# A change to a kernel

A Trainium2 kernel in raw Bass. Each change is traced through the code before it is run; then its result is given, and at the end why.

## The inputs

The reference program's inputs, by name, type and shape:

~~~text
L0_attn_x: float32 [16, 256, 128]
L0_attn_ln_g: float32 [128]
L0_attn_ln_b: float32 [128]
L0_attn_w_qkv: float32 [1024, 128]
L0_attn_w_out: float32 [128, 512]
L0_ffn_router_w: float32 [128, 8]
L0_ffn_router_b: float32 [8]
L0_ffn_sw1: float32 [128, 256]
L0_ffn_sb1: float32 [256]
L0_ffn_sw2: float32 [256, 128]
L0_ffn_sb2: float32 [128]
L0_ffn_rw1: float32 [8, 128, 256]
L0_ffn_rb1: float32 [8, 256]
L0_ffn_rw2: float32 [8, 256, 128]
L0_ffn_rb2: float32 [8, 128]
L1_attn_ln_w: float32 [128]
L1_attn_ln_b: float32 [128]
L1_attn_uv_w: float32 [640, 128]
L1_attn_uv_b: float32 [640]
L1_attn_gamma: float32 [2, 128]
L1_attn_beta: float32 [2, 128]
L1_attn_w: float32 [127]
L1_attn_o_w: float32 [128, 256]
L1_attn_o_b: float32 [128]
L1_ffn_gate_w: float32 [32, 128]
L1_ffn_gate_bias: float32 [32]
L1_ffn_expert_gate: float32 [32, 64, 128]
L1_ffn_expert_up: float32 [32, 64, 128]
L1_ffn_expert_down: float32 [32, 128, 64]
L1_ffn_shared_gate: float32 [128, 128]
L1_ffn_shared_up: float32 [128, 128]
L1_ffn_shared_down: float32 [128, 128]
~~~

## The kernel

This version passes the check below. Parts that the changes do not touch are left out, as marked.

~~~python
from contextlib import ExitStack
import numpy as np
import concourse.bass as bass
from concourse import mybir
F32 = mybir.dt.float32
F32R = mybir.dt.float32r
BF16 = mybir.dt.bfloat16
ALU = mybir.AluOpType
ACT = mybir.ActivationFunctionType
AX_X = mybir.AxisListType.X
P = 128
SEQS, SEQ, D = 16, 256, 128
G = 2
TOK = G * SEQ
TILES = TOK // P
STEPS = SEQS // G
LAST = STEPS - 1
HEADS, DH, WINDOW = 8, 64, 128
PAIRS = HEADS // 2
UNITS = PAIRS * G
E0, HID0 = 8, 256
# ... lines 22 to 24 left out
GE = 256
RING = 4
EPS = 1e-5
MASKED = -3.0e38
# ... lines 29 to 35 left out
class Event:
    def __init__(self, sem, per_step, unit=1):
        self.sem, self.per_step, self.unit = sem, per_step, unit
    @property
    def one(self):
        return self.sem, self.unit
    def at(self, s, i=None):
        done = s * self.per_step + (self.per_step if i is None else i + 1)
        return self.sem, done * self.unit
class Chain:
    def __init__(self, sem):
        self.sem, self.count = sem, 0
    def one(self):
        self.count += 1
        return self.sem, 1
    def last(self):
        return self.sem, self.count
class Waits:
    def __init__(self, engine):
        self.engine, self.met = engine, {}
    def wait_ge(self, sem, value):
        if value > self.met.get(sem, 0):
            self.met[sem] = value
            self.engine.wait_ge(sem, value)
def two_layers(nc, A, out):
    pe, act, dve, pool, sp = nc.tensor, nc.scalar, nc.vector, nc.gpsimd, nc.sync
    with ExitStack() as ctx:
        def sb(name, shape, dt=F32):
            return ctx.enter_context(nc.sbuf_tensor(name, shape, dt))
        def semaphore(name):
            return ctx.enter_context(nc.semaphore("s_" + name))
        def event(name, per_step=1, unit=1):
            return Event(semaphore(name), per_step, unit)
# ... lines 69 to 75 left out
        wide = sb("wide", [P, PAIRS, TOK])
# ... lines 77 to 94 left out
        wo1 = weight("wo1", [P, 2, D])
        sd = weight("sd", [P, P])
        ed = weight("ed", [P, CH1, D])
        relb = weight("relb", [P, 2, SEQ], bass.AP(tensor=A["wext"].tensor, offset=0,
                                                   ap=[[1, P], [P, 2], [1, SEQ]]))
        tri = weight("tri", [P, E0, E0], A["tri"].partition_broadcast(P))
        rw0 = sb("rw0", [P, 2, E0], F32R)
        wqk, wv = sb("wqk", [P, 2, HEADS * DH], F32R), sb("wv", [P, 2, HEADS * DH], F32R)
        uvw = sb("uvw", [P, 2, 5 * P], F32R)
        sgu = sb("sgu", [P, 2, 2, P], F32R)
# ... lines 105 to 112 stand in the diff
        y1r = sb("y1r", [P, TILES, D])
        y0r = sb("y0r", [P, TILES, D])
        stats = sb("stats", [P, 2, TILES, 6])
        mv = sb("mv", [P, 2, TILES, 2])
        ve = sb("ve", [P, 2, 2, TILES])
        rstd = sb("rstd", [P, 2, 2, TILES])
        shift = sb("shift", [P, 2, 2, TILES])
        yc = [sb("yc0", [P, 2, TOK], F32R), sb("yc1", [P, 2, TOK], F32R)]
        zc = sb("zc", [P, 2, TOK], F32R)
        lg0 = sb("lg0", [P, TILES, E0])
# ... lines 123 to 132 left out
        qr = sb("qr", [P, PAIRS, TOK])
        kr = sb("kr", [P, PAIRS, TOK])
        vr = sb("vr", [P, TILES, HEADS, DH])
        nmax = sb("nmax", [P, 3, 4])
        pw = sb("pw", [P, 2, 4, SEQ])
# ... lines 138 to 142 left out
        hid = pw[:, :, :, :].rearrange("p r (a b) k -> p (r a) (b k)", b=2)
# ... lines 144 to 169 left out
        kk = [(pw[:, 0, :, :] if s else qks[:, :, :].rearrange("p a (b k) -> p (a b) k", k=SEQ)).rearrange(
            "p (g j) k -> p g j k", g=G) for s in range(STEPS)]
        qa1, qs1 = qka, qks
        vrow = [rtmp[:, g, :].rearrange("p (b e) -> p b e", e=GE) for g in range(G)]
        gu = sb("gu", [P, 2, TOK])
        y1f = [pw[:, 1, 2:4, :].rearrange("p a k -> p (a k)") if s else gu[:, 0, :] for s in range(STEPS)]
# ... lines 176 to 179 left out
        ps = ctx.enter_context(nc.psum_tensor("ps", [P, 8, 512], F32))
# ... lines 181 to 183 left out
        def bank(k):
            return ps[:, k, :]
        SCORE_RING = (2, 3, 4, 5, 6)
        VALUE_BANK = 1
        TURN_BANKS = (0, 7)
# ... lines 189 to 192 left out
        def score_bank(u, par):
            return SCORE_RING[(2 * u + par) % 5]
        def pt_of(u):
            return pt2 if u % 3 == 2 else pt[:, u % 3, :, :]
        def affine(s, i):
            return qa1[:, i, :] if s else bank((6, 2)[i])
        def columns0(s):
            return yc[0 if s == 0 else 1]
        def columns1(s):
            return yc[1 if s == LAST else 0]
        LOADED = {n: semaphore("w_" + n) for n in weights}
        X = [event("x_even", 1, 16), event("x_odd", 1, 16)]
        OUT = event("out", 1, 16)
        SCRATCH0, SCRATCH1, SCRATCH2 = (event(n, 1, 16) for n in ("scratch0", "scratch1", "scratch2"))
# ... lines 207 to 213 stand in the diff
        Y0_TURNED, Z0_TURNED, Y1_TURNED, Z1_TURNED = (event(n) for n in (
            "y0_turned", "z0_turned", "y1_turned", "z1_turned"))
        Y0_HIGH, Y0_LOW, Y1_COLS, Y1_HIGH, Y1_LOW = (event(n) for n in (
            "y0_high", "y0_low", "y1_cols", "y1_high", "y1_low"))
        Z0_HIGH, Z0_COLS, Z0_LOW, Z1_HIGH, Z1_COLS, Z1_LOW = (event(n) for n in (
            "z0_high", "z0_cols", "z0_low", "z1_high", "z1_cols", "z1_low"))
        WQK_SPLIT, WV_SPLIT, UVW_SPLIT = event("wqk_split"), event("wv_split"), event("uvw_split")
        PROJECTED, SWAPPED, STRAIGHT, TURNED_K, TURNED_Q, ROPED_K, ROPED = (event(n, PAIRS) for n in (
            "projected", "swapped", "straight", "turned_k", "turned_q", "roped_k", "roped"))
        VALUES, VALUE_ROWS = event("values", TILES), event("value_rows", TILES)
        SCORES, MAXIMA, INVERTED, WEIGHED = (event(n, UNITS) for n in (
            "scores", "maxima", "inverted", "weighed"))
        OUT_COLS = event("out_cols", PAIRS)
        EXPS, TRANSPOSED, PT = (event(n, 2 * UNITS) for n in ("exps", "transposed", "pt"))
        DEN_TURNED, DEN_COPIED, NORMALISED = event("den_turned"), event("den_copied"), event("normalised", PAIRS)
        LOGITS0, LOGITS0_ROWS, LOGITS0_LESS, EXP0, WEIGHTS0, WEIGHTS0_TURNED, WT0 = (event(n) for n in (
            "logits0", "logits0_rows", "logits0_less", "exp0", "weights0", "weights0_turned", "wt0"))
        UP0, GELU, DOWN0 = (event(n, 2 * (E0 + 1)) for n in ("up0", "gelu", "down0"))
        WEIGHTED0, ADDED0 = event("weighted0", E0), event("added0", E0 - 2)
        ATTENTION_OUT, JOINED0 = event("attention_out"), event("joined0")
        LAY0, ROWS0, X1, X1S = event("lay0"), event("rows0"), event("x1"), event("x1s")
        LOGITS1, TANH1, WEIGHTS1, WEIGHTS1_TURNED, WT1 = (
            event(n) for n in ("logits1", "tanh1", "weights1", "weights1_turned", "wt1"))
        UV, UV_SILU, AFFINE, SWAPPED1, TURNED1, ROPED1 = (event(n, k) for n, k in (
            ("uv", 3), ("uv_silu", 3), ("affine", 2), ("swapped1", 2), ("turned1", 2), ("roped1", 2)))
        V1, V1_BIASED, V1_SILU, QK1, KERNEL1, KV1, GATED = (event(n, 2) for n in (
            "v1", "v1_biased", "v1_silu", "qk1", "kernel1", "kv1", "gated"))
        GATE, SILU, UP, HH_WEIGHED, DOWN = (event(n, CH1 + 1) for n in (
            "gate", "silu", "up", "hh_weighed", "down"))
        HH_POOL, HH_DVE = event("hh_pool", CH1 - 2), event("hh_dve", 2)
        GATED_OUT, LAY1, ROWS1, OUT_ROWS = event("gated_out"), event("lay1"), event("rows1"), event("out_rows")
        HIGH, LOW = event("high"), event("low", 13)
# ... lines 246 to 256 left out
        def seqs(ap):
            return ap.rearrange("p (g t) -> p g t", g=G)
        def table(rope, i):
            return spread(rope[:, i, :], [(0, G), (1, SEQ)])
        first_loads = ["cols", "wqk", "wv", "rope0", "rw0", "gw", "w1"]
        load_order = first_loads + [n for n in weights if n not in first_loads]
        def load(engine, name):
            t, src = weights[name]
            engine.dma_start(t[tuple(slice(None) for _ in t.shape)], src).then_inc(LOADED[name], 16)
        staged = [("sgu", 0)] + [(n, c) for n in ("eg", "eu") for c in range(0, CH1, 4)]
        SPLIT_RW0, SPLIT_W1, SPLIT_STAGED = 0, 1, 4
        def staging(n):
            name, c = staged[n]
            chunks = 2 if name == "sgu" else 4
            half = gu[:, n % 2, :].rearrange("p (c k) -> p c k", k=P)[:, 0:chunks, :]
            src = A["sgu"] if name == "sgu" else A[name][:, c:c + 4, :]
            parts = [sgu[:, part, :, :] if name == "sgu" else {"eg": eg, "eu": eu}[name][:, part, c:c + 4, :]
                     for part in range(2)]
            return half, src, parts
        def sp_program():
            w = Waits(sp)
            sp.dma_start(xin[:, 0, :, :], A["x"][0]).then_inc(*X[0].one)
            for n, name in enumerate(load_order):
# ... lines 280 to 282 left out
            def stage(n):
                if n >= 2:
                    w.wait_ge(*LOW.at(0, SPLIT_STAGED + n - 2))
                half, src, _ = staging(n)
                sp.dma_start(half, src).then_inc(STAGED[n % 2], 16)
# ... lines 288 to 312 left out
            def weights_layer1(s, n):
# ... lines 314 to 324 left out
                for par in range(2):
                    src = bass.AP(tensor=scratch1.tensor, offset=(4 * n + par) * TOK,
                                  ap=[[0, 64], [2 * TOK, 2], [1, TOK]])
                    sp.dma_start(wb[64 * par:64 * par + 64, 2 * k:2 * k + 2, :], src).then_inc(WB[k], 16)
            def denominators(s):
# ... lines 330 to 341 left out
                for par in range(2):
                    src = bass.AP(tensor=scratch2.tensor, offset=par * TOK,
                                  ap=[[0, 64], [2 * TOK, PAIRS], [1, TOK]])
                    sp.dma_start(wide[64 * par:64 * par + 64, :, :], src).then_inc(*DEN_WIDE.one)
# ... lines 346 to 380 left out
        def pe_program():
            w = Waits(pe)
            freed = {}
            def take(k):
                if k in freed:
                    w.wait_ge(*freed[k])
            def turn_rows(src, k, done, emptied):
                take(k)
                for t in range(TILES):
                    m = pe.transpose(bank(k)[:, t * P:(t + 1) * P], src[:, t, :], ident[:, :])
                m.then_inc(*done.one)
                freed[k] = emptied
# ... lines 393 to 408 left out
            def project(s, p, k):
                w.wait_ge(*WQK_SPLIT.at(0))
                w.wait_ge(*Z0_HIGH.at(s))
                take(k)
                for part in range(2):
                    pe.matmul(bank(k), wqk[:, part, p * P:(p + 1) * P], zc[:, 0, :], start=part == 0, stop=False)
                w.wait_ge(*Z0_LOW.at(s))
                pe.matmul(bank(k), wqk[:, 0, p * P:(p + 1) * P], zc[:, 1, :],
                          start=False, stop=True).then_inc(*PROJECTED.one)
                freed[k] = (ROPED if s else STRAIGHT).at(s, p)
            def values(s, t, k):
                w.wait_ge(*WV_SPLIT.at(0))
                take(k)
                for part in range(2):
                    pe.matmul(bank(k), zc[:, 0, t * P:(t + 1) * P], wv[:, part, :], start=part == 0, stop=False)
# ... lines 424 to 437 stand in the diff
                    for par, b in enumerate(banks):
                        rows = slice(64 * par, 64 * par + 64)
                        q0 = g * SEQ + qt * P
                        m = pe.matmul(ps[:, b, qt * SEQ:(qt + 1) * SEQ], qr[rows, p, q0:q0 + P],
                                      kr[rows, p, g * SEQ:(g + 1) * SEQ], start=False, stop=True,
                                      skip_group_check=True)
                m.then_inc(*SCORES.one)
                for par, b in enumerate(banks):
                    freed[b] = EXPS.at(s, 2 * u + par)
            def turn(s, u, par):
                k = TURN_BANKS[par]
                w.wait_ge(*EXPS.at(s, 2 * u + par))
                take(k)
                for j in range(4):
                    kt, qt = j // 2, j % 2
                    m = pe.transpose(bank(k)[:, j * P:(j + 1) * P],
# ... lines 454 to 459 stand in the diff
                w.wait_ge(*VALUE_ROWS.at(s, 2 * g + 1))
                if g == 0:
                    take(b)
                for kt in range(2):
                    for par in range(2):
                        m = pe.matmul(bank(b)[64 * par:64 * par + 64, g * SEQ:(g + 1) * SEQ],
                                      vr[:, 2 * g + kt, 2 * p + par, :],
                                      pt_of(u)[:, 4 * par + 2 * kt:4 * par + 2 * kt + 2, :].rearrange(
                                          "p q k -> p (q k)"), start=kt == 0, stop=kt == 1)
                m.then_inc(*WEIGHED.one)
                freed[b] = OUT_COLS.at(s, p)
            def weigh_pair(s, p):
                for g in range(G):
                    weigh(s, G * p + g)
            def turn_denominators(s, k):
                w.wait_ge(*INVERTED.at(s))
                take(k)
                for t in range(TILES):
                    m = pe.transpose(bank(k)[0:HEADS, t * P:(t + 1) * P], rden[:, t, :], ident[:, :])
                m.then_inc(*DEN_TURNED.one)
                freed[k] = DEN_COPIED.at(s)
            def logits0(s, k):
                w.wait_ge(*Y0_LOW.at(s))
                w.wait_ge(*LOW.at(0, SPLIT_RW0))
                take(k)
                for t in range(TILES):
                    c, rows = 2 * E0 * t, slice(t * P, (t + 1) * P)
                    pe.matmul(bank(k)[:, c:c + 2 * E0], columns0(s)[:, 0, rows],
                              rw0[:, :, :].rearrange("p a e -> p (a e)"), start=True, stop=False,
                              skip_group_check=True)
                    m = pe.matmul(bank(k)[:, c:c + E0], columns0(s)[:, 1, rows], rw0[:, 0, :],
                                  start=False, stop=True, skip_group_check=True)
                m.then_inc(*LOGITS0.one)
                freed[k] = LOGITS0_ROWS.at(s)
            def turn_weights0(s, k):
                w.wait_ge(*WEIGHTS0.at(s))
                take(k)
                for t in range(TILES):
                    m = pe.transpose(bank(k)[0:E0, t * P:(t + 1) * P], wr0[:, :, t], ident[:, :])
                m.then_inc(*WEIGHTS0_TURNED.one)
                freed[k] = WT0.at(s)
            def up0(s, e):
                for c in range(2):
                    up0_half(s, e, c)
            def up0_half(s, e, c):
                w.wait_ge(*LOW.at(0, SPLIT_W1 + 2))
                w.wait_ge(*Y0_LOW.at(s))
                n = 2 * place0(e) + c
                k = UPS0[n % 2]
                take(k)
                long_product(k, w1[:, 0, e, c * P:(c + 1) * P], w1[:, 1, e, c * P:(c + 1) * P],
                             columns0(s)).then_inc(*UP0.one)
                freed[k] = GELU.at(s, n)
            def down0(s, e):
                w.wait_ge(LOADED["w2"], 16)
                k = ACC if e == E0 else DOWNS0[e % 2]
                for c in range(2):
                    n = 2 * place0(e) + c
                    w.wait_ge(*GELU.at(s, n))
                    if c == 0:
                        take(k)
                    pe.matmul(bank(k), w2[:, e, c, :], hid[:, n % 4, :], start=c == 0,
                              stop=c == 1 and e < E0).then_inc(*DOWN0.one)
                freed[k] = JOINED0.at(s) if e == E0 else WEIGHTED0.at(s, e)
# ... lines 524 to 529 left out
            def rows0(s, k):
                w.wait_ge(*LAY0.at(s))
                take(k)
                for t in range(TILES):
                    m = pe.transpose(bank(k)[:, t * P:(t + 1) * P], lay[:, t * P:(t + 1) * P], ident[:, :])
                m.then_inc(*ROWS0.one)
                freed[k] = X1.at(s)
            def rows1(s, k):
                w.wait_ge(*LAY1.at(s))
                take(k)
                for t in range(TILES):
                    m = pe.transpose(bank(k)[:, t * P:(t + 1) * P], lay[:, t * P:(t + 1) * P], ident[:, :])
                m.then_inc(*ROWS1.one)
                freed[k] = OUT_ROWS.at(s)
            def logits1(s, k):
                w.wait_ge(LOADED["gw"], 16)
                w.wait_ge(*Y1_COLS.at(s))
                take(k)
# ... lines 548 to 551 left out
                freed[k] = TANH1.at(s)
            def turn_weights1(s, k):
                w.wait_ge(*WEIGHTS1.at(s))
                take(k)
                for t in range(TILES):
                    m = pe.transpose(bank(k)[0:E1, t * P:(t + 1) * P], wr1[:, t, :], ident[:, :])
                m.then_inc(*WEIGHTS1_TURNED.one)
                freed[k] = WT1.at(s)
            def uv(s, c, i, k):
                w.wait_ge(*UVW_SPLIT.at(0))
                w.wait_ge(*Z1_LOW.at(s))
                take(k)
                for part in range(2):
                    pe.matmul(bank(k), uvw[:, part, c * P:(c + 1) * P], zc[:, 0, :], start=part == 0, stop=False)
                pe.matmul(bank(k), uvw[:, 0, c * P:(c + 1) * P], zc[:, 1, :],
                          start=False, stop=True).then_inc(*UV.one)
                freed[k] = UV_SILU.at(s, i)
            def v1(s, h, k):
                take(k)
                for t in range(2):
                    tt = 2 * h + t
                    half, rows = bank(k)[:, t * GE:(t + 1) * GE], slice(tt * P, (tt + 1) * P)
                    pe.matmul(half, zc[:, 0, rows], uvw[:, 0, 3 * P:5 * P], start=True, stop=False)
                    pe.matmul(half, zc[:, 0, rows], uvw[:, 1, 3 * P:5 * P], start=False, stop=False)
                    m = pe.matmul(half, zc[:, 1, rows], uvw[:, 0, 3 * P:5 * P], start=False, stop=True)
                m.then_inc(*V1.one)
                freed[k] = V1_BIASED.at(s, h)
            def qk1(s, g, k):
                w.wait_ge(*ROPED1.at(s, 1))
                take(k)
# ... lines 582 to 586 left out
                freed[k] = KERNEL1.at(s, g)
            def kv1(s, g, k):
                w.wait_ge(*KERNEL1.at(s, g))
                w.wait_ge(*V1_SILU.at(s, 1))
                take(k)
# ... lines 592 to 597 left out
                freed[k] = GATED.at(s, g)
            def up1(s, c):
# ... lines 600 to 602 left out
                gate, upw = [[sgu[:, part, n, :] if c < 0 else m[:, part, c, :] for part in range(2)]
                             for n, m in enumerate((eg, eu))]
                take(bg)
                long_product(bg, *gate, columns1(s)).then_inc(*GATE.one)
                freed[bg] = SILU.at(s, c + 1)
                take(bu)
                long_product(bu, *upw, columns1(s)).then_inc(*UP.one)
                freed[bu] = HH_WEIGHED.at(s, c + 1)
            def down1(s, c):
# ... lines 612 to 614 left out
                if c < 0:
                    take(ACC)
                pe.matmul(bank(ACC), sd[:, :] if c < 0 else ed[:, c, :], hh[(c + 1) % len(hh)], start=c < 0,
                          stop=c == CH1 - 1).then_inc(*DOWN.one)
                freed[ACC] = LAY1.at(s)
            def gated_out(s):
                w.wait_ge(LOADED["wo1"], 16)
                w.wait_ge(*GATED.at(s, 1))
                for ec in range(2):
                    m = pe.matmul(bank(ACC), wo1[:, ec, :], gu[:, ec, :], start=False, stop=False)
                m.then_inc(*GATED_OUT.one)
            def attention(s):
                first, second = s == 0, s == 1
                if first:
# ... lines 629 to 650 stand in the diff
                    if u == 4 and second:
                        turn_z1(0, score_bank(4, 1))
                    if u == 5 and second:
                        uv(0, 2, 0, 3)
# ... lines 655 to 663 stand in the diff
                    uv(0, 1, 2, 0)
                    up0(s, E0)
                else:
                    up0_half(s, 0, 0)
                if s > 1:
                    weigh_pair(s, PAIRS - 1)
                else:
                    weigh(s, 7)
                turn_denominators(s, 6)
                if second:
                    up0_half(s, 0, 0)
                up0_half(s, 0, 1)
            def experts0(s):
# ... lines 677 to 716 left out
                if s == 0:
                    scores(n, 0)
                down0(s, 7)
                if s == 0:
                    scores(n, 1)
# ... lines 722 to 756 left out
            def experts1(s):
# ... lines 758 to 804 left out
                if more:
                    scores(n, 0)
# ... lines 807 to 810 left out
                if more:
                    scores(n, 1)
                down1(x, 15)
                if not more:
                    rows1(x, 1)
            w.wait_ge(*CONSTANTS.at(0))
            w.wait_ge(*SHORT_IDENT.at(0))
# ... lines 818 to 823 left out
            for t, k in enumerate((4, 5, 4, 5)):
# ... lines 825 to 843 left out
            rows1(LAST, 4)
        def act_program():
            w = Waits(act)
            for n, name in enumerate(load_order):
# ... lines 848 to 851 left out
            def affine_cols(k, g, b, high, done):
                w.wait_ge(LOADED["cols"], 16)
                for dst, e in ((zc[:, 0, :], high), (bank(k), done)):
                    act.activation(dst, bank(k), ACT.Identity, bias=cols[:, b:b + 1],
# ... lines 856 to 875 left out
            def value_rows(s, t, k):
                w.wait_ge(*VALUES.at(s, t))
                w.wait_ge(*WEIGHED.at(s - 1))
                copy(vr[:, t, :, 0:DH], bank(k).rearrange("p (h d) -> p h d", d=DH), VALUE_ROWS)
            def exps(s, u, par):
                w.wait_ge(*MAXIMA.at(s, u))
                w.wait_ge(*(INVERTED.at(s, u - 3) if u >= 3 else INVERTED.at(s - 1)))
                if u >= 2:
                    w.wait_ge(*TRANSPOSED.at(s, 2 * (u - 2) + par))
                elif s == 1:
                    w.wait_ge(*DOWN0.at(0))
                for qt in range(2):
                    j = 2 * par + qt
                    m = act.activation(
                        pw[:, u % 2, j, :], ps[:, score_bank(u, par), qt * SEQ:(qt + 1) * SEQ], ACT.Exp,
                        bias=nmax[:, u % 3, j:j + 1], scale=1.0, accum_out=den[:, u % 3, j:j + 1])
                m.then_inc(*EXPS.one)
            def pt_copy(s, u, par):
                w.wait_ge(*TRANSPOSED.at(s, 2 * u + par))
                act.activation(pt_of(u)[:, 4 * par:4 * par + 4, :].rearrange("p a q -> p (a q)"),
                               bank(TURN_BANKS[par]), ACT.Copy).then_inc(*PT.one)
            def out_cols(s, p):
                w.wait_ge(*WEIGHED.at(s, G * p + G - 1))
                if p == PAIRS - 1 and s > 1:
# ... lines 900 to 913 left out
            def gelu_half(s, e, c):
                n = 2 * place0(e) + c
                w.wait_ge(*UP0.at(s, n))
                if n < 4:
                    w.wait_ge(*TRANSPOSED.at(s, 2 * 6 + n))
# ... lines 919 to 923 left out
            def lay1(s):
                w.wait_ge(*DOWN.at(s))
                act.activation(lay[:, :], bank(ACC), ACT.Identity, bias=cols[:, C_OB:C_OB + 1],
                               scale=1.0).then_inc(*LAY1.one)
            def normalise(layer, twice, s, dst, src, done):
                w.wait_ge(*SHIFT[layer].at(s))
                for t in range(TILES):
                    m = act.activation(dst[:, t, :], src[:, t, :], ACT.Identity,
# ... lines 932 to 953 left out
            def uv_silu(s, c, i, dst, k):
# ... lines 955 to 957 left out
                elif s == 0:
                    w.wait_ge(*WEIGHED.at(1, 5))
                act.activation(dst, bank(k), ACT.Silu, bias=cols[:, C_UVB + c:C_UVB + c + 1],
                               scale=1.0).then_inc(*UV_SILU.one)
            def affine1(s):
# ... lines 963 to 967 left out
                for i in range(2):
                    act.activation(affine(s, i), bs[:, :], ACT.Identity, bias=cols[:, C_BETA + i:C_BETA + i + 1],
# ... lines 970 to 983 left out
            def attention(s):
                first, second = s == 0, s == 1
                if second:
                    exp0(s)
                if first or second:
                    exps(s, 0, 0)
                    exps(s, 0, 1)
                for u in range(1, UNITS):
                    if u == 3 and second:
                        out_cols(s, 0)
                    exps(s, u, 0)
                    if u == 3 and second:
                        pt_copy(s, 2, 0)
                        pt_copy(s, 2, 1)
                    elif u in (3, 5, 7) and s < 2:
                        out_cols(s, u // G - 1)
                    if u == 4 and first:
                        exp0(s)
                    if u == 6 and first:
                        wt0_copy(s, score_bank(5, 1))
                    if u == 5 and second:
                        z1_cols(0, score_bank(4, 1))
                    exps(s, u, 1)
                    if u in (3, 5) and s > 1:
                        out_cols(s, u // G - 1)
                    if u == 3 and second:
                        z1_rows(0)
                if second:
# ... lines 1012 to 1029 left out
                if second:
# ... lines 1031 to 1077 left out
            def experts1(s):
# ... lines 1079 to 1106 left out
                    y1_high(s)
                for c in range(10, 15):
                    silu(x, c)
                if not more:
                    wt1_copy(s, 6)
                silu(x, 15)
                if more:
                    y1_high(s)
                    exp0(n)
                    exps(n, 0, 0)
# ... lines 1117 to 1123 stand in the diff
            y0_high(0, 7)
            for t, k in enumerate((4, 5, 4, 5)):
                value_rows(0, t, k)
            for s in range(STEPS):
                attention(s)
                if s == 1:
                    experts0_and_chain1(s)
                else:
                    experts0(s)
                if s:
# ... lines 1134 to 1137 left out
        def dve_program():
            w = Waits(dve)
            def own(instruction):
                instruction.then_inc(*DVE_OWN.one())
                w.wait_ge(*DVE_OWN.last())
            def variance(layer, src):
                for t in range(TILES):
                    m = dve.bn_stats(stats[:, layer, t, :], src[:, t, :])
                own(m)
                for t in range(TILES):
                    m = dve.bn_aggr(mv[:, layer, t, :], stats[:, layer, t, :])
                own(m)
# ... lines 1150 to 1174 left out
            def split_wqk():
                w.wait_ge(LOADED["wqk"], 16)
                own(dve.tensor_copy(wqk[:, 0, :], wqk_whole))
# ... lines 1178 to 1202 left out
            def maxima(s, u):
                first, second = score_bank(u, 0), score_bank(u, 1)
                w.wait_ge(*SCORES.at(s, u))
                w.wait_ge(*(EXPS.at(s, 2 * (u - 3) + 1) if u >= 3 else EXPS.at(s - 1)))
                parts = [(first, 0, 2)] if second == first + 1 else [(first, 0, 1), (second, 1, 1)]
                for b, i, n in parts:
                    m = dve.tensor_reduce(
                        nmax[:, u % 3, 2 * i:2 * i + 2 * n],
                        ps[:, b:b + n, :].rearrange("p b (q k) -> p (b q) k", k=SEQ), AX_X, ALU.max, negate=True)
                m.then_inc(*MAXIMA.one)
            def pt_copy(s, u, par):
                if s == 1 and u == 2:
                    return
                if s == 1 and u == 3:
                    w.wait_ge(*PT.at(s, 2 * 2 + 1))
                w.wait_ge(*TRANSPOSED.at(s, 2 * u + par))
                if u >= 3:
                    w.wait_ge(*WEIGHED.at(s, u - 3))
                elif s == 1:
# ... lines 1222 to 1227 stand in the diff
                if u == 0:
                    w.wait_ge(*DEN_TURNED.at(s - 1))
                dve.reciprocal(rden[:, 2 * g:2 * g + 2, 2 * p:2 * p + 2].rearrange("p q h -> p h q"),
                               den[:, u % 3, :].rearrange("p (h q) -> p h q", q=2)).then_inc(*INVERTED.one)
            def rank(gt, eq, rk, value, n):
                other = spread(value, [(n, TILES), (0, n), (1, n)])
                self_ = spread(value, [(n, TILES), (1, n), (0, n)])
                dve.tensor_tensor(gt[:, :, :, :], other, self_, ALU.is_gt)
                own(dve.tensor_tensor(eq[:, :, :, :], other, self_, ALU.is_equal))
                own(dve.tensor_tensor(eq[:, :, :, :], eq[:, :, :, :],
                                      spread(tri[:, :, :], [(0, TILES), (E0, n), (1, n)]), ALU.mult))
                own(dve.tensor_tensor(gt[:, :, :, :], gt[:, :, :, :], eq[:, :, :, :], ALU.add))
                own(dve.tensor_reduce(rk[:, :], gt[:, :, :, :].rearrange("p t e f -> p (t e) f"),
                                      AX_X, ALU.add))
            def route0_logits(s, k):
# ... lines 1243 to 1245 left out
                own(dve.tensor_tensor(lg0[:, :, :], parts[:, :, 0, :], spread(rb0[:, :], [(0, TILES), (1, E0)]),
# ... lines 1247 to 1249 left out
            def route0_top(s):
                for t in range(TILES):
                    m = dve.max(top0[:, t, :], lg0[:, t, :])
                own(m)
                own(dve.memset(top0[:, :, 2:8], NONE))
                for t in range(TILES):
                    m = dve.match_replace(mr0[:, t, :], top0[:, t, :], lg0[:, t, :], TAKEN)
                own(m)
# ... lines 1258 to 1260 left out
            def route0_weights(s):
                w.wait_ge(*EXP0.at(s))
                w.wait_ge(*SCRATCH0.at(s - 1))
                own(dve.tensor_reduce(sm0[:, :], pr0[:, :, :], AX_X, ALU.add))
                own(dve.reciprocal(mx0[:, :], sm0[:, :]))
                own(dve.tensor_tensor(pr0[:, :, :], pr0[:, :, :], spread(mx0[:, :], [(1, TILES), (0, E0)]),
# ... lines 1267 to 1270 left out
            def weigh0(s, e):
# ... lines 1272 to 1274 left out
                if e == 0:
                    w.wait_ge(*WEIGHED.at(s))
# ... lines 1277 to 1308 left out
            def route1_scores(s):
                w.wait_ge(LOADED["gb"], 16)
                w.wait_ge(*TANH1.at(s))
                own(dve.tensor_scalar(sc1[:, :, :].rearrange("p t e -> p (t e)"), er1[:, :], 0.5, 0.5,
                                      ALU.mult, ALU.add))
                own(dve.tensor_tensor(ch1[:, :, :], sc1[:, :, :], spread(gb[:, :], [(0, TILES), (1, E1)]),
                                      ALU.add))
            def route1_groups(s):
                for i in range(TILES * GROUPS):
                    m = dve.max(top[:, i, :], flat[:, i, :])
                own(m)
                own(dve.tensor_tensor(gs1[:, :, :].rearrange("p t g -> p (t g)"),
                                      top[:, :, 0], top[:, :, 1], ALU.add))
            def route1_mask(s):
                rank(gt1, eq1, rk1, gs1[:, :, :], GROUPS)
                own(dve.tensor_scalar(gm1[:, :], rk1[:, :], 2.0, None, ALU.is_lt))
                mk = mk1[:, :, :].rearrange("p t (g e) -> p (t g) e", g=GROUPS)
                own(dve.tensor_tensor(mk, flat, spread(gm1[:, :], [(1, TILES * GROUPS), (0, E1 // GROUPS)]),
                                      ALU.mult))
                own(dve.tensor_scalar(mk1[:, :, :], mk1[:, :, :], 0.0, None, ALU.add))
            def route1_top(s):
                for t in range(TILES):
                    m = dve.max(top[:, t, :], mk1[:, t, :])
                own(m)
                for t in range(TILES):
                    m = dve.match_replace(mr1[:, t, :], top[:, t, :], mk1[:, t, :], TAKEN)
                own(m)
            def route1_weights(s):
                own(dve.tensor_tensor(mr1[:, :, :], mr1[:, :, :], mk1[:, :, :], ALU.not_equal))
                own(dve.tensor_tensor(mr1[:, :, :], mr1[:, :, :], sc1[:, :, :], ALU.mult))
                own(dve.tensor_reduce(sm1[:, :], mr1[:, :, :], AX_X, ALU.add))
                own(dve.tensor_scalar(sm1[:, :], sm1[:, :], 1e-20, None, ALU.add))
                own(dve.reciprocal(sm1[:, :], sm1[:, :]))
# ... lines 1342 to 1354 left out
            def rope1_add(s, i):
                w.wait_ge(LOADED["rope1"], 16)
                own(dve.tensor_tensor(seqs(affine(s, i)), seqs(affine(s, i)), table(rope1, 0), ALU.mult))
# ... lines 1358 to 1362 left out
            def kernel1(s, g, k):
                w.wait_ge(LOADED["relb"], 16)
                w.wait_ge(*QK1.at(s, g))
                own(dve.scalar_tensor_tensor(
# ... lines 1367 to 1397 left out
                    dve.tensor_tensor(hh[h], hh[h], sgl[:, (c + 1) % 3, :], ALU.mult).then_inc(*HH_DVE.one)
            def split_high(high, whole):
                dve.tensor_copy(high, whole).then_inc(*HIGH.one)
            def attention(s):
                first, second = s == 0, s == 1
                if first:
                    maxima(s, 0)
                    maxima(s, 1)
                    route0_logits(0, 6)
# ... lines 1407 to 1416 stand in the diff
                        out_rows(s - 2, 1)
                    if u and u < UNITS - 2 or u == 0 and s < 2:
                        maxima(s, u + 2)
                    invert(s, u)
                    if u == 1 and second:
                        variance1(0)
                    if u == 2 and second:
                        route0_weights(s)
                        shifts(1, 0)
                    if u == 1 and first:
                        route0_top(s)
                    if u == 2 and first:
                        route0_less(s)
                    if u == 4 and first:
                        route0_weights(s)
                    if u == 5 and first:
                        variance0(1)
                    if u == 4 and second:
                        z1_low(0, score_bank(4, 1))
                    if u == 6 and second:
                        v1_bias(0, 0, 5)
                if second:
                    v1_bias(0, 1, 2)
                    variance0(2)
                if first:
                    shifts(0, 1)
            def experts0(s):
                x, n, first, more = s - 1, s + 1, s == 0, s < LAST
# ... lines 1445 to 1468 left out
                if first:
# ... lines 1470 to 1472 left out
                if first:
# ... lines 1474 to 1477 left out
                if first:
# ... lines 1479 to 1481 left out
                if first:
# ... lines 1483 to 1577 left out
            dve.wait_ge(*CONSTANTS.at(0))
# ... lines 1579 to 1598 left out
            for c in range(-1, CH1):
                weighted(LAST, c)
            out_rows(LAST, 4)
        def pool_program():
            w = Waits(pool)
            def own(instruction):
                instruction.then_inc(*POOL_OWN.one())
                w.wait_ge(*POOL_OWN.last())
            def constants():
                own(pool.memset(ident[:, :], 0.0))
# ... lines 1609 to 1620 stand in the diff
                                   ALU.pow).then_inc(*RSTD[layer].one)
            def rope_turn(s, p):
                h = p % 2
                w.wait_ge(LOADED["rope0"], 16)
                w.wait_ge(*SWAPPED.at(s, p))
                w.wait_ge(*SCORES.at(s - 1))
                pool.tensor_tensor(seqs(kr[:, p, :]), seqs(qks[:, h, :]), table(rope0, 1),
                                   ALU.mult).then_inc(*TURNED_K.one)
                pool.tensor_tensor(seqs(qr[:, p, :]), seqs(qks[:, h, :]), table(rope0, 3),
                                   ALU.mult).then_inc(*TURNED_Q.one)
# ... lines 1631 to 1664 left out
            def split(high, low, whole):
                own(pool.tensor_copy(high, whole))
                split_low(low, whole, high)
            def split_wv():
                w.wait_ge(LOADED["wv"], 16)
                own(pool.tensor_copy(wv[:, 0, :], wv_whole))
                pool.tensor_tensor(wv[:, 1, :], wv_whole, wv[:, 0, :].bitcast(F32),
                                   ALU.subtract).then_inc(*WV_SPLIT.one)
            def split_uvw():
                w.wait_ge(LOADED["uvw"], 16)
                own(pool.tensor_copy(uvw[:, 0, :], uvw_whole))
                pool.tensor_tensor(uvw[:, 1, :], uvw_whole, uvw[:, 0, :].bitcast(F32),
                                   ALU.subtract).then_inc(*UVW_SPLIT.one)
            def split_w1(i):
                w.wait_ge(LOADED["w1"], 16)
                rows = slice(3 * i, 3 * i + 3)
                split(w1[:, 0, rows, :], w1[:, 1, rows, :], w1_whole[:, rows, :])
            def split_staged(n):
                w.wait_ge(STAGED[n % 2], 16 * (n // 2 + 1))
                half, _, parts = staging(n)
                split(*parts, half)
# ... lines 1686 to 1768 left out
            def experts1(s):
# ... lines 1770 to 1773 left out
                    gate_hidden(x, c)
                if s + 2 < STEPS:
                    power(0, s + 2)
                gate_hidden(x, 6)
                rope1_turn(s, 0)
                gate_hidden(x, 7)
                rope1_turn(s, 1)
                for c in range(8, CH1 - 2):
                    gate_hidden(x, c)
# ... lines 1783 to 1788 stand in the diff
            rope_turn(0, 1)
            w.wait_ge(*HIGH.at(0))
            split_low(rw0[:, 1, :], rw0_whole[:, :], rw0[:, 0, :])
            for s in range(STEPS):
                attention(s)
                if s == 1:
                    experts0_and_chain1(s)
                else:
                    experts0(s)
# ... lines 1798 to 1807 left out
def shape_constants():
    f4 = np.float32
    half = np.arange(0, DH, 2).astype(np.float64)
    inv = (1.0 / 10000.0 ** (half / DH)).astype(f4).astype(np.float64)
    base = (half + 0.4 * DH) / (1.4 * DH)
    tok = np.arange(SEQ, dtype=np.float64)
    rope0 = np.zeros((P, 4, SEQ), f4)
    for part, (shift, sign, gain) in enumerate(((WINDOW, -1.0, 1.0), (2 * WINDOW, 1.0, DH ** -0.5))):
        pos = tok + shift - WINDOW
        ang = np.outer(inv, pos)
        sc = base[:, None] ** (sign * (pos - 3 * WINDOW // 2) / (WINDOW // 2)) * gain
        for head in range(2):
            rows = slice(64 * head, 64 * head + 64)
            rope0[rows, 2 * part, :] = np.repeat(np.cos(ang) * sc, 2, axis=0)
            s = np.repeat(np.sin(ang) * sc, 2, axis=0)
            s[0::2] *= -1.0
            rope0[rows, 2 * part + 1, :] = s
# ... lines 1825 to 1833 left out
def lay_out(i):
    def t(a):
        return np.asarray(a)
    rows = lambda a: t(a).reshape(STEPS, TILES, P, D).transpose(0, 2, 1, 3)
# ... lines 1838 to 1851 left out
    two = lambda a: t(a).reshape(CH1, 2 * HID1, D).transpose(2, 0, 1)
    return {
        "x": rows(i["L0_attn_x"]),
# ... lines 1855 to 1888 left out
~~~

## The check

Each version is built for the chip and then run in the instruction-level simulator with its race detector on. The run must end, and the outputs must be finite and agree with the reference within bounds. A version can fail by a data race, a semaphore race, a deadlock, NaN or inf, wrong values, a read of memory that it has not written, or a refusal by the build. The simulator fills memory that was never written with NaN and refuses most reads of bytes that still belong to an earlier tile. The race detector takes semaphore waits and drains, with what follows from them, as order. Queue order serves between TensorE's matmuls and transposes, except in the row-tile case below; on another engine it does not order a compute instruction's write after an earlier compute instruction's read, whatever the distance. It also counts as data races, when nothing orders them, two engines on one PSUM bank and 32-partition quadrant, reads included; two matmuls from different row tiles of one tiling mode into one bank and quadrant; and two Pool instructions in which different Q7 cores both read or both write the same 16 partitions, the cores being counted from each operand's start partition. A wait on an engine's compute instruction covers its earlier compute instructions. Most reads of SBUF or PSUM bytes last written under another tensor's name are refused, padding included.

## Change 1, to the kernel above

~~~diff
--- before.py
+++ after.py
@@ -105,8 +105,8 @@
         eg = sb("eg", [P, 2, CH1, P], F32R)
         eu = sb("eu", [P, 2, CH1, P], F32R)
         ident = sb("ident", [P, P])
-        short_ident = sb("short_ident", [P, P], BF16)
-        mask = sb("mask", [P, 2, P], BF16)
+        short_ident = sb("short_ident", [P, 2, P], BF16)
+        mask = sb("mask", [P, 2, 2, P], BF16)
         half_power = sb("half_power", [P, 2, TILES])
         x1 = sb("x1", [P, TILES, D])
         x1s = sb("x1s", [P, TILES, D])
@@ -207,7 +207,8 @@
         DEN_WIDE = event("den_wide", 2, 16)
         WB = [semaphore(f"wb{k}") for k in range(RING)]
         STAGED = [semaphore(f"staged{k}") for k in range(2)]
-        CONSTANTS, IDENT, SHORT_IDENT = event("constants"), event("ident"), event("short_ident")
+        CONSTANTS, IDENT, SHORT_IDENT = event("constants"), event("ident"), event("short_ident", 2)
+        MASKS = event("masks")
         VARIANCE, RSTD = [event("variance0"), event("variance1")], [event("rstd0"), event("rstd1")]
         SHIFT = [event("shift0"), event("shift1")]
         Y0_ROWS, Z0_ROWS, Y1_ROWS, Z1_ROWS = (event(n) for n in ("y0_rows", "z0_rows", "y1_rows", "z1_rows"))
@@ -424,14 +425,20 @@
                 pe.matmul(bank(k), zc[:, 1, t * P:(t + 1) * P], wv[:, 0, :],
                           start=False, stop=True).then_inc(*VALUES.one)
                 freed[k] = VALUE_ROWS.at(s, t)
+            def half_rows(h):
+                return slice(64 * h, 64 * h + 64)
             def scores(s, u):
                 p, g = u // G, u % G
                 banks = [score_bank(u, par) for par in range(2)]
                 for b in banks:
                     take(b)
-                    pe.matmul(ps[:, b, P:3 * P], short_ident[:, :],
-                              mask[:, :, :].rearrange("p q k -> p (q k)"), start=True, stop=False,
-                              skip_group_check=True)
+                w.wait_ge(*MASKS.at(0))
+                for h in range(2):
+                    for par, b in enumerate(banks):
+                        rows = half_rows(par)
+                        pe.matmul(ps[:, b, P:3 * P], short_ident[rows, h, :],
+                                  mask[rows, h, :, :].rearrange("p q k -> p (q k)"), start=h == 0, stop=False,
+                                  skip_group_check=True)
                 w.wait_ge(*ROPED_K.at(s, p))
                 w.wait_ge(*ROPED.at(s, p))
                 for qt in range(2):
@@ -454,6 +461,19 @@
                                      pw[:, u % 2, 2 * par + qt, kt * P:(kt + 1) * P], ident[:, :])
                 m.then_inc(*TRANSPOSED.one)
                 freed[k] = PT.at(s, 2 * u + par)
+            def turn_by_halves(s, u):
+                for par, k in enumerate(TURN_BANKS):
+                    w.wait_ge(*EXPS.at(s, 2 * u + par))
+                    take(k)
+                for j in range(8):
+                    par, kt, qt = j // 4, j // 2 % 2, j % 2
+                    for h, k in enumerate(TURN_BANKS):
+                        m = pe.transpose(bank(k)[:, j * 64:j * 64 + 64],
+                                         pw[half_rows(h), u % 2, 2 * par + qt, kt * P:(kt + 1) * P],
+                                         ident[half_rows(h), half_rows(h)])
+                m.then_inc(TRANSPOSED.sem, 2)
+                for h, k in enumerate(TURN_BANKS):
+                    freed[k] = PT.at(s, 2 * u + h)
             def weigh(s, u):
                 p, g, b = u // G, u % G, VALUE_BANK
                 w.wait_ge(*PT.at(s, 2 * u + 1))
@@ -629,22 +649,34 @@
                     scores(s, 0)
                     logits0(0, 6)
                     scores(s, 1)
-                for u in range(UNITS):
+                if s > 1:
+                    turn(s, 0, 0)
+                    turn(s, 0, 1)
+                    rows1(s - 2, 1)
+                    scores(s, 2)
+                    for u in range(1, UNITS - 1):
+                        if u > 1 and u % G == 1:
+                            weigh_pair(s, u // G - 1)
+                        if u < 3:
+                            scores(s, u + 2)
+                        turn_by_halves(s, u)
+                        if 2 < u < UNITS - 2:
+                            scores(s, u + 2)
+                    up0_half(s, E0, 0)
+                    weigh_pair(s, PAIRS - 2)
+                    turn(s, 7, 0)
+                    turn(s, 7, 1)
+                    up0_half(s, E0, 1)
+                for u in range(UNITS if s < 2 else 0):
                     if u > 1 and second:
                         weigh(s, u - 1)
-                    if s > 1 and u > 1 and u % G == 1:
-                        weigh_pair(s, u // G - 1)
                     turn(s, u, 0)
                     if u and first or u == 1 and second:
                         weigh(s, u - 1)
                     if u == 0 and second:
                         rows0(0, VALUE_BANK)
-                    if u < 3 and s > 1:
-                        scores(s, u + 2)
                     turn(s, u, 1)
-                    if u == 0 and s > 1:
-                        rows1(s - 2, 1)
-                    if u < UNITS - 2 and (u > 2 or s < 2):
+                    if u < UNITS - 2:
                         scores(s, u + 2)
                     if u == 5 and first:
                         turn_weights0(s, score_bank(5, 1))
@@ -655,9 +687,9 @@
                     if u == 6 and second:
                         uv(0, 0, 1, 4)
                         v1(0, 0, 5)
-                    if u == 6 and not second:
+                    if u == 6 and first:
                         up0_half(s, E0, 0)
-                    if u == 7 and not second:
+                    if u == 7 and first:
                         up0_half(s, E0, 1)
                 if second:
                     v1(0, 1, 2)
@@ -1117,7 +1149,10 @@
                     exps(n, 0, 1)
                 lay1(x)
             w.wait_ge(*IDENT.at(0))
-            act.activation(short_ident[:, :], ident[:, :], ACT.Identity).then_inc(*SHORT_IDENT.one)
+            act.activation(short_ident[:, 0, :], ident[:, :], ACT.Identity)
+            for h in range(2):
+                act.activation(short_ident[:, 1, (1 - h) * 64:(1 - h) * 64 + 64], ident[:, h * 64:h * 64 + 64],
+                               ACT.Identity).then_inc(*SHORT_IDENT.one)
             z0_rows(0)
             y0_rows(0)
             z0_cols(0, 6)
@@ -1222,6 +1257,12 @@
                     w.wait_ge(*LAY0.at(0))
                 dve.tensor_copy(pt_of(u)[:, 4 * par:4 * par + 4, :].rearrange("p a q -> p (a q)"),
                                 bank(TURN_BANKS[par])).then_inc(*PT.one)
+            def pt_copy_half(s, u, h):
+                w.wait_ge(*TRANSPOSED.at(s, 2 * u + 1))
+                if u >= 3:
+                    w.wait_ge(*WEIGHED.at(s, u - 3))
+                dve.tensor_copy(pt_of(u)[:, :, 64 * h:64 * h + 64],
+                                bank(TURN_BANKS[h]).rearrange("p (a q) -> p a q", q=64)).then_inc(*PT.one)
             def invert(s, u):
                 p, g = u // G, u % G
                 w.wait_ge(*EXPS.at(s, 2 * u + 1))
@@ -1407,10 +1448,11 @@
                     rope_out(s, 1, 3)
                     rope_in(s, 3, 1)
                 for u in range(UNITS):
-                    pt_copy(s, u, 0)
+                    copied = pt_copy_half if s > 1 and 0 < u < UNITS - 1 else pt_copy
+                    copied(s, u, 0)
                     if u == 0 and s > 1:
                         maxima(s, 2)
-                    pt_copy(s, u, 1)
+                    copied(s, u, 1)
                     if u == 0 and second:
                         x1_rows(0, VALUE_BANK)
                     if u == 1 and s > 1:
@@ -1609,12 +1651,25 @@
                 pool.affine_select(out=ident[:, :], in_=ident[:, :], compare_op=ALU.not_equal, fill=1.0,
                                    base=0, pattern=[[-1, P]], channel_multiplier=1).then_inc(*IDENT.one)
                 pool.memset(half_power[:, :, :], -0.5)
-                own(pool.memset(mask[:, :, :], 0.0))
+                own(pool.memset(mask[:, :, :, :], 0.0))
                 for qt, sign in enumerate((1, -1)):
-                    m = pool.affine_select(out=mask[:, qt, :], in_=mask[:, qt, :], compare_op=ALU.is_ge,
+                    m = pool.affine_select(out=mask[:, 0, qt, :], in_=mask[:, 0, qt, :], compare_op=ALU.is_ge,
                                            fill=MASKED, base=0, pattern=[[-sign, P]],
                                            channel_multiplier=sign)
                 m.then_inc(*CONSTANTS.one)
+            def masks_further_on():
+                for qt, sign in enumerate((1, -1)):
+                    for b in range(2):
+                        part = mask[:, 1, qt, b * 64:b * 64 + 64]
+                        own(pool.affine_select(out=part, in_=part, compare_op=ALU.is_ge, fill=MASKED,
+                                               base=sign * (-64 if b == 0 else 0), pattern=[[-sign, 64]],
+                                               channel_multiplier=sign))
+                        side = 1 if b == 0 else -1
+                        m = pool.affine_select(out=part, in_=part, compare_op=ALU.is_ge,
+                                               fill=0.0 if (b == 0) == (qt == 0) else MASKED,
+                                               base=-64 if b == 0 else 63, pattern=[[0, 64]],
+                                               channel_multiplier=side)
+                m.then_inc(*MASKS.one)
             def power(layer, s):
                 w.wait_ge(*VARIANCE[layer].at(s))
                 pool.tensor_tensor(rstd[:, layer, :, :], ve[:, layer, :, :], half_power[:, :, :],
@@ -1783,6 +1838,7 @@
                 if s < LAST:
                     shortcut(s)
             constants()
+            masks_further_on()
             power(0, 0)
             split_wv()
             rope_turn(0, 0)
~~~

### Trace

**Step 1. The hunks.**
- H1: `short_ident` becomes [P,2,P] bf16 and `mask` becomes [P,2,2,P] bf16.
- H2: `SHORT_IDENT` counts 2 per step; new semaphore `MASKS`.
- H3: `scores` opens each score bank with two K=64 matmuls (rows `half_rows(par)`, h=0,1) after a wait on `MASKS`.
- H4: new `turn_by_halves`, with 16 K=64 transposes into banks 0 and 7, `TRANSPOSED` +2, and `freed` set from `PT`.
- H5, H6: PE `attention` for s>1 is rewritten; the old loop is kept for s<2.
- H7: ACT writes `short_ident[:,0]` and a half-swapped `short_ident[:,1]`.
- H8, H9: DVE `pt_copy_half` is used for s>1, u=1..6.
- H10: Pool writes `mask[:,0]` as before; new `masks_further_on` writes `mask[:,1]`.
- H11: `masks_further_on()` is called right after `constants()`.

**Step 2. H1, H2, H7.** Growth is 256 B plus 512 B per partition, so the space sum is skipped. `SHORT_IDENT.at(0)` is now 2, met by two `then_inc` of 1. The wait on the later ACT instruction covers the first write to `short_ident[:,0,:]`. The three writes are disjoint, and all follow `w.wait_ge(*IDENT.at(0))`. This closes.

**Step 3. H10 and H11, the Pool sequence, run by hand.** `own(x)` increments `POOL_OWN` on x and then waits, so it orders what comes after x and nothing else.

1. qt=0, b=0, instruction A0: `own(pool.affine_select(out=part, in_=part, ...))` on `mask[:,1,0,0:64]`. It reads zeros from the memset, which `own(pool.memset(mask...))` ordered. A wait follows.
2. Instruction B0: `m = pool.affine_select(out=part, in_=part, ...)` on the same part. It is ordered after A0 by that wait. It carries no increment and no wait follows.
3. qt=0, b=1, instruction A1 on `mask[:,1,0,64:128]`. It is issued directly after B0 with no wait between them. Its bytes are disjoint from B0's.
4. B1 follows, then A2 on `mask[:,1,1,0:64]`, again disjoint. The last trip has A3 and B3 on `mask[:,1,1,64:128]`, and B3 increments `MASKS`.

Does an unwaited pair such as B0 and A1 race? The bytes differ. The check's Q7 rule concerns different cores on the same 16 partitions, counted from each operand's start partition. Every operand here starts at partition 0 with 128 partitions, so core k serves partitions 16k..16k+15 throughout. The neighbours are also clean:
- Before A0, the `CONSTANTS` select writes `mask[:,0,1,:]`, which is disjoint.
- After B3, `power(0,0)` touches `rstd`, `ve` and `half_power`. The `half_power` memset precedes the `own` wait.

The `MASKS` wait covers all earlier Pool instructions, so no race is found here.

**Step 4. Mask values.** The original keeps 0 where `sign*(p - j) >= 0`. For qt=0, M0[q,j] is 0 where q≥j. For qt=1, M1[q,j] is 0 where j≥q.

The matmul gives out[m] = Σ_k short_ident[k,h,m]·mask[k,h].
- par=0, h=0: rows 0..63 of the identity give output rows 0..63 = M[0..63].
- par=0, h=1: `short_ident[k,1,64:128] = ident[k,0:64]`, so k<64 maps to m=k+64. `mask[k,1]` must equal M[k+64].
- par=1, h=0: output rows 64..127 = M[64..127].
- par=1, h=1: k≥64 maps to m=k−64. `mask[k,1]` must equal M[k−64].

The four parts of `mask[:,1]`, with j' the column inside the part:
- qt=0, b=0 (j=j'): for p<64, p+64≥j always holds, so 0 is needed; for p≥64 the keep condition is p−64≥j'. A keeps where −64+p−j'≥0. B keeps where p−64≥0 and otherwise fills 0.0, since (b==0)==(qt==0). Correct.
- qt=0, b=1 (j=64+j'): p<64 keeps where p≥j'; p≥64 is all masked. A has base 0 and keeps p−j'≥0. B keeps 63−p≥0 and otherwise fills MASKED. Correct.
- qt=1, b=0: p<64 is all masked; p≥64 keeps j'≥p−64. A keeps 64−p+j'≥0. B fills MASKED for p<64. Correct.
- qt=1, b=1: p<64 keeps j'≥p; p≥64 needs all 0. A keeps j'−p≥0. B fills 0.0 for p≥64. Correct.

Each output element receives MASKED from at most one h and 0 from the other, so −3e38 is never doubled into inf.

**Step 5. H3, PSUM banks and row tiles.** For u=0 the banks are 2 and 3; for u=2 they are 6 and 2. Bank b of parity par gets both mask matmuls from rows `half_rows(par)`, and the score matmuls use `rows = slice(64*par, 64*par+64)`, which is the same row tile. The two row tiles write different banks at the same time.

The ring hands a bank to the other parity later; bank 2 is par 0 at u=0 and par 1 at u=2. `take(b)` there waits on the earlier unit's `EXPS.at(s, 2u+par)`, which follows `MAXIMA`, which follows `SCORES`, so the earlier tile's writes are ordered.

h=0 has `start=True`, which the Trainium skill ("PSUM — Partial Sum Buffer") says clears the bits over the whole bank in the written quadrants, here all four since M=128. h=1 then adds on columns 128..383. The scores overwrite columns 0..127 and 384..511 and add in between, as intended.

**Step 6. H4, transposes.** The input is `pw[64 rows, ..., 128 cols]` and the output is [128,64] at column j·64 for j=0..7, filling 512 columns. Bank 0 is written only from rows 0..63 and bank 7 only from rows 64..127, with the identity block on the same partitions.

Are earlier writers of banks 0 and 7 ordered? At u=1, `take(0)` waits on `PT.at(s,0)` and `take(7)` on `PT.at(s,1)`. At u=7, `turn` takes `PT.at(s,12)` and `PT.at(s,13)`, each after `TRANSPOSED.at(s,13)`. Both `EXPS` waits precede all transposes.

The count per step is 1+1+6·2+1+1 = 16 = 2·UNITS. ACT waits on `TRANSPOSED.at(s, 2(u−2)+par)`. For par=0 and u=3 this is 16s+3, a value the semaphore skips by going from 16s+2 to 16s+4. Only one increment can meet that wait, the +2. How the detector treats a skipped value is something the Trainium skill does not say; this remains a residual risk.

**Step 7. H8, layout.** `turn` stores slot 4·par + 2·kt + qt. In the new code j = 4par+2kt+qt and half h holds q columns 64h.., which matches `pt_of(u)[:, :, 64*h:64*h+64]`. `weigh` waits on `PT.at(s,2u+1)`, which covers both copies. Slot reuse at u=1,2 is unguarded in both copy forms for s>1, and against the earlier `weigh` reads of the slots it is ordered through `TRANSPOSED`, since the PE's earlier `weigh` calls precede those transposes in queue order. The ACT `pt_copy` calls printed are for s=1; lines 1012 to 1077 are left out.

**Step 8. H5, deadlock for s>1.**
- `scores(s,2)` needs EXPS(0,0) for bank 2, which is already met. It now follows `rows1(s-2,1)`, which needs `LAY1`, and ACT issues that right after `exps(n,0,·)`. DVE's `maxima(s,2)` sits before `pt_copy(0,1)`, which PE first needs at u=1, so there is no cycle.
- u=1: `scores(3)` takes banks 3 and 4, needing EXPS(0,1) and EXPS(1,0). `turn_by_halves(1)` needs both exps of unit 1, which wait only on MAXIMA(1).
- u=2: `scores(4)` takes banks 5 and 6, needing EXPS(1,1) and EXPS(2,0). The latter waits on TRANSPOSED(0), which is done.
- u=3: `weigh_pair(0)` needs PT of unit 1 and `OUT_ROWS`, both earlier on DVE. `exps(3,1)` precedes `out_cols(0)`.
- u=5: `weigh_pair(1)` needs PT(3), which waits on WEIGHED(0), and OUT_COLS(0). `turn_by_halves(5)` needs PT(4), which waits on WEIGHED(1). All are done.
- u=6: PT(5) waits on WEIGHED(2), issued at u=5.
- `up0_half(E0,0)` comes after unit 6, as before, and the `gelu_half` waits of 13 and 14 are met by the +2.

The counts are `scores` for u=2..7 and pairs 0,1,2 here, with pair 3 later.

**Step 9. Weighing.** No certain fault was found. The riskiest new accesses are the row-tiled PSUM writes, closed by one row tile per bank and `take(k)`. Possible but unshown faults are a semaphore-race report on the skipped `TRANSPOSED` values and unseen users of the banks. A pass is the expected outcome.

Verdict before the run: it passes the check (chance of passing: 66 in 100).

### Result

The version passed the check.

## Why change 1 passed

A near version failed with a data race:

~~~text
PsumBankConflict: PSUM bank conflict (core 0): PE WRITE(ps) and the earlier PE WRITE(ps) both use PSUM bank 2, partitions 0-31, and nothing orders them: the earlier instruction is PE instruction #33 and engine PE is only synchronized with PE instructions through #26. PSUM collision: two Tensor Engine matmuls from different row tiles (stationary operands at SBUF partitions 0 and 64, tiling mode 64x128) write the same PSUM bank quadrant (partitions 0-127 and 0-127) without ordering. The PE array runs different row tiles of one tiling mode concurrently; on trn2 this is NRT error 1004 (PSUM_COLLISION) at 4 or more fp32 columns per matmul and silently wrong sums at 1-2 columns.
[cut]
~~~

From that version to this one (the hunks that bear on the fault; 7 others are left out):

~~~diff
--- before.py
+++ after.py
@@ -432,9 +433,10 @@
                 for b in banks:
                     take(b)
+                w.wait_ge(*MASKS.at(0))
                 for h in range(2):
                     for par, b in enumerate(banks):
-                        rows = half_rows((par + h) % 2)
-                        pe.matmul(ps[:, b, P:3 * P], short_ident[rows, :],
-                                  mask[rows, :, :].rearrange("p q k -> p (q k)"), start=h == 0, stop=False,
+                        rows = half_rows(par)
+                        pe.matmul(ps[:, b, P:3 * P], short_ident[rows, h, :],
+                                  mask[rows, h, :, :].rearrange("p q k -> p (q k)"), start=h == 0, stop=False,
                                   skip_group_check=True)
                 w.wait_ge(*ROPED_K.at(s, p))
@@ -464,16 +466,13 @@
                     w.wait_ge(*EXPS.at(s, 2 * u + par))
                     take(k)
-                for h in range(2):
-                    for j in range(4):
-                        kt, qt = j // 2, j % 2
-                        for par, k in enumerate(TURN_BANKS):
-                            half = (par + h) % 2
-                            rows, c = half_rows(half), j * P + 64 * half
-                            m = pe.transpose(bank(k)[:, c:c + 64],
-                                             pw[rows, u % 2, 2 * par + qt, kt * P:(kt + 1) * P],
-                                             ident[rows, rows])
+                for j in range(8):
+                    par, kt, qt = j // 4, j // 2 % 2, j % 2
+                    for h, k in enumerate(TURN_BANKS):
+                        m = pe.transpose(bank(k)[:, j * 64:j * 64 + 64],
+                                         pw[half_rows(h), u % 2, 2 * par + qt, kt * P:(kt + 1) * P],
+                                         ident[half_rows(h), half_rows(h)])
                 m.then_inc(TRANSPOSED.sem, 2)
-                for par, k in enumerate(TURN_BANKS):
-                    freed[k] = PT.at(s, 2 * u + par)
+                for h, k in enumerate(TURN_BANKS):
+                    freed[k] = PT.at(s, 2 * u + h)
             def weigh(s, u):
                 p, g, b = u // G, u % G, VALUE_BANK
~~~

Both versions split 128-row PE instructions into two 64-row tiles, so the exposed place is PSUM. The message states the rule: matmuls from different row tiles of one tiling mode may not write the same bank quadrant unordered. The Trainium skill ("PSUM — Partial Sum Buffer") agrees that such tiles need software synchronisation on one bank.

In the near version `rows = half_rows((par + h) % 2)` sends, for u=0 and par=0, rows 0..63 (h=0) and then rows 64..127 (h=1) into `score_bank(0, 0)` = bank 2 with no wait between. That fits "bank 2" and "SBUF partitions 0 and 64", so these two mask matmuls are likely the pair, #33 being the earlier. Its `turn_by_halves` has the same fault through `half = (par + h) % 2` on banks 0 and 7 (not run, the first fault ended that run).

The passing version keeps one row tile per bank. `rows = half_rows(par)` matches the score matmuls' `slice(64 * par, 64 * par + 64)`; the other 64 output rows come from the half-swapped `short_ident[:, 1]` and `mask[:, 1]`, ordered by `SHORT_IDENT` and `MASKS`. The transposes write bank `TURN_BANKS[h]` only from `half_rows(h)`, and `pt_copy_half` reassembles the columns. When the ring hands bank 2 to the other parity at u=2, `take(b)` waits on `EXPS`. The chip was not run.

The trace in hindsight. Steps 5 and 6 decided it: one row tile per bank.

Step 7 holds in "the PE's earlier `weigh` calls precede those transposes in queue order". A wait on `TRANSPOSED` does cover earlier PE work, and that orders u=2 after the previous step's unit 5 reading `pt2`. For u=0 and u=1 the slots were read by units 6 and 7 of the previous step, in `weigh_pair(s, PAIRS - 1)` (single `weigh` calls when that step is 1), which likewise precede them, so the ordering after those reads stands. Step 8 is false in saying that the exps of unit 1 "wait only on MAXIMA(1)": `exps` also waits on `INVERTED.at(s - 1)`, which the previous step meets, so no cycle follows.

The pass settles step 6's doubt: waits on the skipped `TRANSPOSED` values drew no semaphore race. Steps 7 and 8 rested partly on left-out ACT and DVE lines, and on the left-out `place0`, which sets the values of the `gelu_half` waits for expert `E0`.

To carry over. When a change splits matmuls or transposes into 64-row tiles, list for each PSUM bank the start partition of every PE writer between two waits that cover the earlier PE writes to it (a wait on operands alone need not); a second start partition of the same tiling mode in one bank and quadrant needs a semaphore wait that covers the earlier write or an explicit drain, another bank or quadrant, or a move to the first start partition.
